# A change to a kernel

A Trainium2 kernel in raw Bass. Each change is traced through the code before it is run; then its result is given, and at the end why.

## The inputs

From the reference program:

~~~python
kernel_name = 'mk_macaron_d1_jaxref_r8_235b13'
~~~

The reference program's inputs, by name, type and shape:

~~~text
L0_attn_x: float32 [8, 512, 128]
L0_attn_Wq: float32 [128, 1024]
L0_attn_Wk: float32 [128, 1024]
L0_attn_Wv: float32 [128, 1024]
L0_attn_Wproj: float32 [1024, 128]
L0_attn_q_rms_w: float32 [64]
L0_attn_k_rms_w: float32 [64]
L0_attn_omega: float32 [16]
L0_attn_u: float32 [16, 64]
L0_ffn_W1: float32 [512, 128]
L0_ffn_b1: float32 [512]
L0_ffn_W2: float32 [128, 512]
L0_ffn_b2: float32 [128]
L0_ffn_scale: float32 []
~~~

## The kernel

This version passes the check below. Parts that the changes do not touch are left out, as marked.

~~~python
import math
from contextlib import ExitStack
import concourse.bass as bass
from concourse import mybir
ALU = mybir.AluOpType
ACT = mybir.ActivationFunctionType
AX = mybir.AxisListType
F32 = mybir.dt.float32
F16 = mybir.dt.float16
BF16 = mybir.dt.bfloat16
P = 128
LN_EPS = 1e-5
RMS_EPS = 1e-5
U_EPS = 1e-6
W_UP = 64.0
QKV_UP = 16.0
MASKED = -60000.0
EXP_SET = "natural_log_exp_and_others"
LAST, THIS, NEXT = -1, 0, 1
# ... lines 20 to 39 stand in the diff
     ("yt", 3, THIS), ("v", 0, 1, NEXT), ("gate", 0, NEXT), ("t", 0, NEXT), ("t", 1, NEXT)],
    [("s", 9, THIS), ("pl", 9, THIS), ("gr", 0, NEXT), ("pv", 8, THIS), ("t", 2, NEXT), ("t", 3, NEXT),
     ("h", "c", LAST), ("v", 0, 2, NEXT), ("v", 0, 3, NEXT)],
# ... lines 43 to 49 stand in the diff
     ("qk", 1, 3, NEXT), ("yt", 5, THIS), ("a", 6, NEXT), ("qkn", 1, 2, NEXT), ("qkn", 1, 3, NEXT)],
    [("s", 14, THIS), ("pl", 14, THIS), ("gl", 1, NEXT), ("pv", 13, THIS), ("a", 7, NEXT), ("gate", 1, NEXT)],
    [("s", 15, THIS), ("wp", 2, THIS), ("nm", 0, NEXT), ("yt", 6, THIS), ("pl", 15, THIS), ("t", 4, NEXT),
     ("t", 5, NEXT), ("pv", 14, THIS), ("t", 6, NEXT)],
]
BODY = sum(SLOTS, [])
PART = {
    "lead": [s for s in BODY if s[-1] == NEXT],
    "first": [s for s in BODY if s[-1] != LAST],
    "body": BODY,
    "final": [s for s in BODY if s[-1] != NEXT],
    "tail": [s for s in BODY if s[-1] == LAST],
}
# ... lines 63 to 73 stand in the diff
def macaron(nc: bass.Bass, x, Wq, Wk, Wv, Wproj, q_rms_w, k_rms_w, omega, u, W1, b1, W2, b2, scale, out):
    B, T, C = x.shape
    H, D = u.shape
    HD = H * D
    F = W1.shape[0]
    TB = T // P
    FB = F // P
# ... lines 81 to 86 stand in the diff
    assert units("body") % len(RING) == 0
    REGION = {0: (0, 512), 1: (512, 384), 3: (896, 128), 2: (1024, 256)}
    SCOLS = 1280
    SBANK = [((0,), 0, 512), ((1, 3), 512, 512), ((2,), 1024, 256)]
    with ExitStack() as ctx:
        def sb(name, shape, dt=F32):
            return ctx.enter_context(nc.sbuf_tensor(name, shape, dt))
        def sem(name):
            return ctx.enter_context(nc.semaphore(name))
        ps = ctx.enter_context(nc.psum_tensor("ps", [P, 8, 512], F32))
        Y_BANK = 3
        ident = sb("ident", [P, P])
        ident16 = sb("ident16", [P, P], F16)
        causal16 = sb("causal16", [P, P], F16)
# ... lines 101 to 107 stand in the diff
        wqkv_h = sb("wqkv_h", [P, 3 * HD], F16)
        wqkv_l = sb("wqkv_l", [P, 3 * HD], F16)
        wp_h = sb("wp_h", [P, NP, C], F16)
        wp_l = sb("wp_l", [P, NP, C], F16)
        wu = sb("wu", [P, H])
# ... lines 113 to 120 stand in the diff
        kw = sb("kw", [P, 1])
        qws = sb("qws", [P, 1])
        kws = sb("kws", [P, 1])
        om = sb("om", [P, H])
# ... lines 125 to 129 left out
        x_in = sb("x_in", [P, TB, C])
        x_1 = sb("x_1", [P, TB, C])
        x_att = sb("x_att", [P, TB, C])
        x_2 = sb("x_2", [P, TB, C])
        x_out = sb("x_out", [P, TB, C])
        NORMS = ("a", "att", "c")
        stats = {n: sb(f"stats_{n}", [P, TB, 6]) for n in NORMS}
        mv = {n: sb(f"mv_{n}", [P, TB, 2]) for n in NORMS}
        veps = {n: sb(f"veps_{n}", [P, TB]) for n in NORMS}
        lnv = {n: sb(f"lnv_{n}", [P, TB]) for n in NORMS}
        rstd = {n: sb(f"rstd_{n}", [P, TB]) for n in NORMS}
        z = {n: sb(f"z_{n}", [P, TB, C]) for n in ("a", "att")}
# ... lines 142 to 150 stand in the diff
        hid = sb("hid", [P, FB, T])
        hid_l = sb("hid_l", [P, FB, T], F16)
        sq = sb("sq", [P, 2, 2, 512])
        ss = sb("ss", [P, TB, 2 * HH])
        ssl = sb("ssl", [P, TB, 2 * HH])
        rs = sb("rs", [P, TB, 2 * HH])
        qkn = sb("qkn", [P, 2, HH // 2, TB * P])
        v_buf = sb("v_buf", [P, 2 * TB * H * (D + 1)], F16)
        v_hl = v_buf[:, :].rearrange("p (a t h n) -> p a t h n", a=2, t=TB, h=H)
        q1 = sb("q1", [P, H, T], F16)
        k1 = sb("k1", [P, H, T], F16)
        q2 = sb("q2", [P, H, T], F16)
        k2 = sb("k2", [P, H, T], F16)
# ... lines 164 to 169 left out
        gate = sb("gate", [P, TB, HH])
# ... lines 171 to 186 left out
        hid_h = hid[:, :, :].bitcast(BF16)[:, :, 1::2]
# ... lines 188 to 197 left out
        s_wffn = sem("s_wffn")
        s_wload = sem("s_wload")
        s_unit = sem("s_unit")
        s_const = sem("s_const")
        s_icol = sem("s_icol")
        s_rows16 = sem("s_rows16")
# ... lines 204 to 220 left out
        s_grow = sem("s_grow")
        s_mrow = sem("s_mrow")
        s_var = {n: sem(f"s_var_{n}") for n in NORMS}
        s_lnv = {n: sem(f"s_lnv_{n}") for n in NORMS}
# ... lines 225 to 230 stand in the diff
        s_sq = sem("s_sq")
        s_sqsum = sem("s_sqsum")
        s_ssl = sem("s_ssl")
        s_rs = sem("s_rs")
# ... lines 235 to 249 left out
        def row_of(a):
            return a.rearrange("(o n) -> o n", o=1)
        class Part:
            def __init__(self, part, before, rounds=0):
                self.part, self.before, self.rounds = part, before, rounds
# ... lines 255 to 261 stand in the diff
            def bank(self, stage, i=0):
                return ps[:, RING[self.unit(stage, i)[0]], :]
            def room(self, eng, stage, i=0):
                r, uses = self.unit(stage, i)
                if not (isinstance(uses, int) and uses == 0):
                    eng.wait_ge(work_taken[r], uses)
            def full(self, eng, stage, i=0):
                r, uses = self.unit(stage, i)
                eng.wait_ge(work_full[r], uses + 1)
            def taken(self, eng, stage, i=0, then=None):
                r, uses = self.unit(stage, i)
                if then is None or self.unit(then)[0] != r:
                    eng.wait_ge(work_taken[r], uses + 1)
            def filled_by(self, ins, stage, i=0):
                ins.then_inc(work_full[self.unit(stage, i)[0]], 1)
            def taken_by(self, ins, stage, i=0):
                ins.then_inc(work_taken[self.unit(stage, i)[0]], 1)
        def run(eng, do, at_part=None):
            def stages(part, b):
                for s in PART[part.part]:
                    if s[0] in do:
                        do[s[0]](part, s, b + s[-1], *s[1:-1])
            n = units("lead")
            stages(Part("lead", 0), -1)
            stages(Part("first", n), 0)
            n += units("first")
            if at_part:
                at_part("body")
            with eng.Fori(1, B - 1) as b:
                stages(Part("body", n, (b - 1) * (units("body") // len(RING))), b)
            if at_part:
                at_part("final")
            n += (B - 2) * units("body")
            stages(Part("final", n), B - 1)
            stages(Part("tail", n + units("final")), B)
        @block.sync
        def _(sp):
            sp.dma_start(w1ld, W1.rearrange("(a p) n -> p a n", p=P)).then_inc(s_wffn, 16)
# ... lines 300 to 306 stand in the diff
                sp.dma_start(ub, row_of(u.rearrange("h d -> (h d)")).broadcast_to([P, HD])).then_inc(s_wload, 16)
                sp.dma_start(kwb[:, :], row_of(k_rms_w).broadcast_to([P, D])).then_inc(s_wload, 16)
                for i, w in enumerate((Wq, Wk, Wv)):
                    sp.dma_start(wld[:, i * HD:(i + 1) * HD], w).then_inc(s_wload, 16)
                sp.dma_start(wpl, Wproj.rearrange("(a p) n -> p a n", p=P)).then_inc(s_wload, 16)
                for n in range(2):
                    sp.dma_start(qw[n * D:(n + 1) * D, :], q_rms_w.rearrange("(p o) -> p o", o=1)).then_inc(s_unit, 16)
                    sp.dma_start(kw[n * D:(n + 1) * D, :], k_rms_w.rearrange("(p o) -> p o", o=1)).then_inc(s_unit, 16)
                sp.wait_ge(s_rows16, 1)
                sp.dma_start(q1[GROW:GROW + 4, :, :], rows16[0:4, :].unsqueeze(1).broadcast_to([4, H, T])).then_inc(s_rows, 16)
                sp.wait_ge(s_zeros, 1)
                sp.dma_start(k1[MROW:MROW + 1, :, :], rows16[4:5, :].unsqueeze(1).broadcast_to([1, H, T])).then_inc(s_rows, 16)
            def load_x(part, s, b, n):
                if n == "a":
                    if not (isinstance(b, int) and b == 0):
# ... lines 322 to 327 stand in the diff
                        sp.dma_start(dst[:, hf * HH + n:(hf + 1) * HH:2, :],
                                     qkn16[n * D:(n + 1) * D, j, :, lo * T:(lo + 1) * T]).then_inc(done, 16)
                sp.wait_ge(s_hi, b * H + (hf + 1) * HH)
                place(q1[0:D, :, :], 0, 0, s_grow)
                place(k1[0:D, :, :], 1, 0, s_grow)
                part.taken(sp, ("gr", *s[1:]))
                for r in range(4):
                    sp.dma_start(k1[GROW + r:GROW + r + 1, hf * HH:(hf + 1) * HH, :],
# ... lines 336 to 338 left out
                part.taken(sp, ("t", 4 * hf + 3, s[-1]), 1)
                place(q2[D:P, :, :], 0, 1, s_dup)
                place(k2[0:D, :, :], 1, 1, s_dup)
            def max_rows(part, s, b, hf):
                part.taken(sp, s)
                sp.dma_start(q1[MROW:MROW + 1, hf * HH:(hf + 1) * HH, :], nmt[:, :]).then_inc(s_mrow, 16)
            def rows_and_parts(part, s, b, hf):
                gate_rows(part, ("gr", *s[1:]), b, hf)
# ... lines 347 to 357 stand in the diff
            g = nc.gpsimd
            g.memset(ident[:, :], 0.0).then_inc(s_const, 1)
# ... lines 360 to 366 stand in the diff
                   allow_small_or_imprecise_dtypes=True).then_inc(s_icol, 1)
            for t, n in ((rms_eps, RMS_EPS), (half, 0.5)):
                g.memset(t[:, :], n).then_inc(s_const, 1)
# ... lines 370 to 376 stand in the diff
            g.affine_select(out=causal16[:, :], in_=causal16[:, :], compare_op=ALU.is_ge, fill=MASKED, base=0,
# ... lines 378 to 388 stand in the diff
            def gate_weights(part, s, b):
                u3 = ub.rearrange("p (h n) -> p h n", h=H)
                uk3 = uk.rearrange("p (h n) -> p h n", h=H)
                k3 = wld[:, HD:2 * HD].rearrange("p (h n) -> p h n", h=H)
                pool.wait_ge(s_wload, 16 * 6)
                g.tensor_tensor(uk3, k3, u3, ALU.mult).then_inc(s_uk, 1)
                pool.wait_ge(s_uk, 1)
                g.tensor_tensor(uk3, uk3, kwb[:, :].unsqueeze(1).broadcast_to([P, H, D]), ALU.mult).then_inc(s_uk, 1)
# ... lines 397 to 399 left out
            def prepared(part, s, b):
                pool.wait_ge(s_prepared, 1)
            def exponentials_lo(part, s, b, h):
                n = b * H + h
                if not (isinstance(n, int) and n < 2):
                    pool.wait_ge(s_pv, n - 1)
                for j, (_, col, width) in enumerate(SBANK):
                    pool.wait_ge(s_exp, n * 3 + j + 1)
# ... lines 408 to 414 stand in the diff
            def hidden_lo(part, s, b, n):
                for r in range(FB):
                    part.taken(pool, s, r)
                    g.tensor_tensor(hid_l[:, r, :], hid[:, r, :], hid_h[:, r, :], ALU.subtract).then_inc(s_hid_l[n], 1)
            def over_rms(part, s, b, hf, t):
                pool.wait_ge(s_rs, (b * 2 + hf) * TB + t + 1)
                for j in range(2):
                    qk = qkn[:, j, :, t * P:(t + 1) * P].rearrange("p i (h n) -> p i h n", n=D)
                    r = rs[:, t, j * HH:(j + 1) * HH].rearrange("p (i h) -> p i h", h=2)
                    g.tensor_tensor(qk, qk, r.unsqueeze(3).broadcast_to([P, HH // 2, 2, D]), ALU.mult).then_inc(s_qkn, 1)
            run(pool, {"weights": gate_weights, "prepare": length_of_u, "prepared": prepared, "pl": exponentials_lo,
                       "qkn": over_rms, "m": weights_lo, "h": hidden_lo})
        @block.scalar
        def _(act):
# ... lines 429 to 433 left out
            a.activation(om_n[:, :], om_e[:, :], ACT.Ln, bias=1.0).then_inc(s_oml, 1)
            act.wait_ge(s_setup, 1)
            def attention_weights(part, s, b):
                act.wait_ge(s_wload, 16 * 6)
                a.activation(wqkv_h[:, :], wld, ACT.Copy, scale=QKV_UP).then_inc(s_whi, 1)
                a.activation(wp_h[:, :, :], wpl, ACT.Copy, scale=W_UP).then_inc(s_whi, 1)
# ... lines 440 to 451 stand in the diff
                    part.full(act, s, r)
# ... lines 453 to 462 stand in the diff
                    act.wait_ge(s_grow, g * 128)
                    act.wait_ge(s_dup, g * 128)
                blk = g * TB + t
                for j in range(2):
                    part.full(act, s, j)
                    if not (isinstance(blk, int) and blk < 2):
                        act.wait_ge(s_sqsum, (blk - 2) * 2 + j + 1)
                    a.activation(sq[:, t % 2, j, :], part.bank(s, j), ACT.Square).then_inc(s_sq, 1)
                    part.taken_by(a.activation(qkn[:, j, :, t * P:(t + 1) * P],
                                               part.bank(s, j).rearrange("p (i n) -> p i n", n=P), ACT.Copy), s, j)
            def inverse_rms(part, s, b, hf, t):
                blk = (b * 2 + hf) * TB + t
                act.wait_ge(s_sqsum, blk * 2 + 2)
                a.activation(ssl[:, t, :], ss[:, t, :], ACT.Ln, bias=rms_eps[:, :],
                             scale=1.0 / (D * QKV_UP * QKV_UP)).then_inc(s_ssl, 1)
                act.wait_ge(s_ssl, blk + 1)
                a.activation(rs[:, t, :], ssl[:, t, :], ACT.Exp, scale=-0.5).then_inc(s_rs, 1)
            def inverse_root(part, s, b, n):
# ... lines 481 to 483 left out
                a.activation(rstd[n][:, :], lnv[n][:, :], ACT.Exp, scale=-0.5).then_inc(s_rstd[n], 1)
            def gate_softplus(part, s, b, hf):
# ... lines 486 to 488 left out
                a.activation(lgl[:, :, :], lge[:, :, :], ACT.Ln, bias=1.0).then_inc(s_lgl, 1)
            def hi_parts(part, s, b, p):
                for j, w in enumerate((qws, kws)):
                    part.full(act, s, j)
                    a.activation(qkn16[:, j, p % 4, 0:T], part.bank(s, j), ACT.Identity, scale=w[:, :]).then_inc(s_hi, 1)
            def v_hi(part, s, b, j, t):
                part.full(act, s)
                a.activation(v_hl[:, 0, t, j * HH:(j + 1) * HH, 0:D], part.bank(s).rearrange("p (h n) -> p h n", n=D),
                             ACT.Copy).then_inc(s_v_h, 1)
            def exponentials(part, s, b, h):
# ... lines 499 to 501 left out
                for j, (_, col, width) in enumerate(SBANK):
# ... lines 503 to 505 left out
                    c = slice(col, col + width)
                    a.activation(pt[:, h % 2, c], ps[:, j, 0:width], ACT.Exp).then_inc(s_exp, 1)
            def y_hi(part, s, b, p):
# ... lines 509 to 520 stand in the diff
                pe.transpose(ps[:, 1, r * P:(r + 1) * P], w2ld[:, r * P:(r + 1) * P], ident[:, :]).then_inc(s_w12_ps, 1)
            pe.wait_ge(s_setup, 1)
            def prepared(part, s, b):
                pe.wait_ge(s_prepared, 1)
                pe.wait_ge(s_rows, 32)
            def product(dst, ah, al, bh, bl, first=True, last=True):
                pe.matmul(dst, ah, bh, start=first, stop=False)
                pe.matmul(dst, ah, bl, start=False, stop=False)
                return pe.matmul(dst, al, bh, start=False, stop=last)
            def turn(part, s, src):
                part.room(pe, s)
                for t in range(TB):
# ... lines 533 to 575 stand in the diff
                for j in range(2):
                    w = slice(j * HD + hf * 512, j * HD + hf * 512 + 512)
                    c = slice(t * P, (t + 1) * P)
                    part.room(pe, s, j)
                    part.filled_by(product(part.bank(s, j), zt_h["att"][:, c], zt_l["att"][:, c], wqkv_h[:, w],
                                           wqkv_l[:, w]), s, j)
            def project_v(part, s, b, j, t):
                w = slice(2 * HD + j * 512, 2 * HD + j * 512 + 512)
                c = slice(t * P, (t + 1) * P)
                part.room(pe, s)
                part.filled_by(product(part.bank(s), zt_h["att"][:, c], zt_l["att"][:, c], wqkv_h[:, w], wqkv_l[:, w]), s)
            def gate_logits(part, s, b, hf):
                w = slice(hf * HH, (hf + 1) * HH)
                part.room(pe, s)
                for t in range(TB):
                    c = slice(t * P, (t + 1) * P)
                    mm = product(part.bank(s)[:, t * HH:(t + 1) * HH], zt_h["att"][:, c], zt_l["att"][:, c], wu_h[:, w],
                                 wu_l[:, w])
                part.filled_by(mm, s)
            def gate_rows(part, s, b, hf):
                pe.wait_ge(s_gt, b * 2 + hf + 1)
                part.room(pe, s)
                for t in range(TB):
                    mm = pe.transpose(part.bank(s)[0:4 * HH, :].bitcast(F16)[:, t * P:(t + 1) * P],
                                      gt[:, t, :, :].rearrange("p r h -> p (r h)"), ident16[:, :])
                part.filled_by(mm, s)
            def turn_heads(part, s, b, p):
                pe.wait_ge(s_qkn, (b * 2 + p // 4 + 1) * TB * 2)
                for j in range(2):
                    part.room(pe, s, j)
                    for t in range(TB):
                        mm = pe.transpose(part.bank(s, j)[:, t * P:(t + 1) * P],
                                          qkn[:, j, p % 4, t * P:(t + 1) * P], ident[:, :])
                    part.filled_by(mm, s, j)
            def max_scores(part, s, b, h):
                pe.wait_ge(s_grow, (b * 2 + h // HH + 1) * 128)
                for i, blocks in enumerate(((3,), (2, 0), (1,))):
                    part.room(pe, s, i)
                    for ib in blocks:
                        keys = (ib + 1) * P
                        col = 384 if len(blocks) == 2 and ib == 0 else 0
                        dst = part.bank(s, i)[:, col:col + keys]
                        pe.matmul(dst, q1[0:MROW, h, ib * P:keys], k1[0:MROW, h, 0:keys], start=True, stop=False)
                        mm = pe.matmul(dst[:, ib * P:keys], ident16[:, :], causal16[:, :], start=False, stop=True)
                    part.filled_by(mm, s, i)
            def turn_max(part, s, b, hf):
                part.taken(pe, ("a", hf * HH + HH - 1, s[-1]), 2, then=s)
                part.room(pe, s)
                for t in range(TB):
                    mm = pe.transpose(part.bank(s)[0:HH, :].bitcast(F16)[:, t * P:(t + 1) * P],
                                      negm[:, t, hf * HH:(hf + 1) * HH], ident16[:, :])
                part.filled_by(mm, s)
            def scores(part, s, b, h):
# ... lines 629 to 632 left out
                for j, (blocks, first, _) in enumerate(SBANK):
                    if not (isinstance(n, int) and n == 0):
                        pe.wait_ge(s_exp, (n - 1) * 3 + j + 1)
                    for kb in blocks:
                        col, width = REGION[kb]
                        dst = ps[:, j, col - first:col - first + width]
# ... lines 639 to 641 left out
                        mm = pe.matmul(dst[:, 0:P], ident16[:, :], causal_t16[:, :], start=False, stop=True)
                    mm.then_inc(s_s_ps, 1)
            def weighted(part, s, b, h):
# ... lines 645 to 652 left out
                for ib in range(TB):
                    dst = ps[:, Y_BANK, ib * (D + 1):(ib + 1) * (D + 1)]
                    for kb in range(ib + 1):
                        col = REGION[kb][0] + (ib - kb) * P
                        c = slice(col, col + P)
                        mm = product(dst, pt_h[:, h % 2, c], pt_l[:, h % 2, c], v_hl[:, 0, kb, h, :], v_hl[:, 1, kb, h, :],
                                     kb == 0, kb == ib)
                mm.then_inc(s_pv, 1)
            def turn_y(part, s, b, p):
                pe.wait_ge(s_y, b * H + 2 * p + 2)
                turn(part, s, lambda t: ytok[:, p % 2, t, :])
            def project_out(part, s, b, i):
                part.taken(pe, ("yt", 2 * i + 1, s[-1]), then=s)
                part.room(pe, s)
                for t in range(TB):
                    c = slice(t * P, (t + 1) * P)
                    for n in range(2):
# ... lines 670 to 678 stand in the diff
        def _(dve):
            d = nc.vector
            steps = {"n": 0, "start": None}
            PER_ITERATION = 16
            def link(ins, rounds=0):
                steps["n"] += 1
                ins.then_inc(dve_step, 1)
                dve.wait_ge(dve_step, rounds * PER_ITERATION + steps["n"])
# ... lines 687 to 689 left out
                else:
                    assert steps["n"] - steps["start"] == PER_ITERATION, steps
                    steps["n"] = steps["start"] + (B - 2) * PER_ITERATION
# ... lines 693 to 702 stand in the diff
            dve.wait_ge(s_w12_ps, 2 * FB)
            d.tensor_scalar(w1s[:, :], ps[:, 0, :], W_UP, None, ALU.mult)
            d.tensor_scalar(w2s[:, :], ps[:, 1, :], W_UP, None, ALU.mult).then_inc(s_setup, 1)
            dve.wait_ge(s_setup, 1)
# ... lines 707 to 713 stand in the diff
                link(d.tensor_tensor(usq, ub, ub, ALU.mult))
                d.tensor_reduce(om_n[:, :], usq.rearrange("p (h n) -> p h n", h=H), AX.X, ALU.add).then_inc(s_usq, 1)
                dve.wait_ge(s_whi, 1)
                d.scalar_tensor_tensor(wqkv_l[:, :], wld, QKV_UP, wqkv_h[:, :], ALU.mult, ALU.subtract)
                dve.wait_ge(s_whi, 2)
                d.scalar_tensor_tensor(wp_l[:, :, :], wpl, W_UP, wp_h[:, :, :], ALU.mult, ALU.subtract)
                d.tensor_scalar(qws[:, :], qw[:, :], 1.0 / (math.sqrt(D) * QKV_UP), None, ALU.mult)
                d.tensor_scalar(kws[:, :], kw[:, :], 1.0 / QKV_UP, None, ALU.mult)
                dve.wait_ge(s_uk, 2)
                d.tensor_reduce(wu[:, :], uk.rearrange("p (h n) -> p h n", h=H), AX.X, ALU.add)
                dve.wait_ge(s_unorm, 1)
                link(d.tensor_scalar(un[:, :], un[:, :], U_EPS, None, ALU.max))
                link(d.reciprocal(un[:, :], un[:, :]))
                link(d.scalar_tensor_tensor(wu[:, :], wu[:, :], W_UP / math.sqrt(D), un[:, :], ALU.mult, ALU.mult))
                link(d.tensor_copy(wu_h[:, :], wu[:, :]))
                d.tensor_tensor(wu_l[:, :], wu[:, :], wu_h[:, :], ALU.subtract)
# ... lines 730 to 732 left out
            def statistics(part, s, b, n):
                src = {"a": x_in, "att": x_1, "c": x_2}[n]
# ... lines 735 to 737 left out
                for t in range(TB):
                    ins = d.bn_stats(stats[n][:, t, :], src[:, t, :])
                link(ins, r)
                d.memset(veps[n][:, :], LN_EPS)
                for t in range(TB):
                    ins = d.bn_aggr(mv[n][:, t, :], stats[n][:, t, :])
                link(ins, r)
                d.tensor_tensor(veps[n][:, :], mv[n][:, :, 1], veps[n][:, :], ALU.add).then_inc(s_var[n], 1)
            def rounds(b, s):
                return 0 if isinstance(b, int) else b - s[-1] - 1
            def normalize(part, s, b, n):
                src = {"a": x_in, "att": x_1, "c": x_2}[n]
                dve.wait_ge(s_rstd[n], b + 1)
                for t in range(TB):
# ... lines 752 to 787 stand in the diff
                part.taken_by(d.scalar_tensor_tensor(dst[:, :, :].rearrange("p t c -> p (t c)"), part.bank(s),
                                                     1.0 / (W_UP * QKV_UP), src[:, :, :].rearrange("p t c -> p (t c)"),
                                                     ALU.mult, ALU.add), s)
                part.taken(dve, s)
            def square_sums(part, s, b, hf, t):
                blk = (b * 2 + hf) * TB + t
                for j in range(2):
                    dve.wait_ge(s_sq, blk * 2 + j + 1)
                    d.tensor_reduce(ss[:, t, j * HH:(j + 1) * HH], sq[:, t % 2, j, :].rearrange("p (h n) -> p h n", n=D), AX.X,
                                    ALU.add).then_inc(s_sqsum, 1)
            def take_logits(part, s, b, hf):
                r = rounds(b, s)
                part.full(dve, s)
                dve.wait_ge(s_rs, (b * 2 + hf + 1) * TB)
                part.taken_by(d.scalar_tensor_tensor(lg[:, :, :], part.bank(s)[:, 0:TB * HH].rearrange("p (t h) -> p t h", h=HH),
                                                     1.0 / W_UP, rs[:, :, HH:2 * HH], ALU.mult, ALU.mult), s)
# ... lines 804 to 806 left out
            def gates(part, s, b, hf):
# ... lines 808 to 817 left out
                d.tensor_tensor(gt[:, :, 3, :], jgate[:, :, :], gt[:, :, 2, :], ALU.subtract).then_inc(s_gt, 1)
# ... lines 819 to 830 left out
            def maxima(part, s, b, h):
                for i, blocks in enumerate(((3,), (2, 0), (1,))):
                    part.full(dve, s, i)
                    for ib in blocks:
                        col = 384 if len(blocks) == 2 and ib == 0 else 0
                        ins = d.tensor_reduce(negm[:, ib, h:h + 1], part.bank(s, i)[:, col:col + (ib + 1) * P], AX.X, ALU.max,
# ... lines 837 to 844 left out
            def over_sums(part, s, b, h):
# ... lines 846 to 850 left out
                d.tensor_tensor(ytok[:, (h // 2) % 2, :, (h % 2) * D:(h % 2 + 1) * D], y[:, :, 0:D],
                                rden[:, :].unsqueeze(2).broadcast_to([P, TB, D]), ALU.mult).then_inc(s_y, 1)
            def v_lo(part, s, b, j, t):
                part.full(dve, s)
                dve.wait_ge(s_v_h, (b * 2 + j) * TB + t + 1)
                hs = slice(j * HH, (j + 1) * HH)
                part.taken_by(d.tensor_tensor(v_hl[:, 1, t, hs, 0:D], part.bank(s).rearrange("p (h n) -> p h n", n=D),
                                              v_hl[:, 0, t, hs, 0:D], ALU.subtract), s)
            def y_lo(part, s, b, p):
# ... lines 860 to 868 stand in the diff
        "L0_attn_omega", "L0_attn_u", "L0_ffn_W1", "L0_ffn_b1", "L0_ffn_W2", "L0_ffn_b2", "L0_ffn_scale"]
def kernel(**inputs):
    import numpy as np
# ... lines 872 to 885 left out
~~~

## The check

Each version is built for the chip and then run in the instruction-level simulator with its race detector on. The run must end, and the outputs must be finite and agree with the reference within bounds. A version can fail by a data race, a semaphore race, a deadlock, NaN or inf, wrong values, a read of memory that it has not written, or a refusal by the build. The simulator fills memory that was never written with NaN and refuses most reads of bytes that still belong to an earlier tile.

## Change 1, to the kernel above

~~~diff
--- before.py
+++ after.py
@@ -20,20 +20,20 @@
 SLOTS = [
     [("s", 0, THIS), ("ln1", "a", NEXT), ("pl", 0, THIS), ("gr", 1, THIS), ("pv", 15, LAST), ("ln2", "a", NEXT),
      ("t", 7, THIS), ("v", 1, 0, THIS)],
-    [("s", 1, THIS), ("pl", 1, THIS), ("pv", 0, THIS), ("sel", "a", NEXT), ("v", 1, 1, THIS), ("v", 1, 2, THIS),
+    [("s", 1, THIS), ("pl", 1, THIS), ("pv", 0, THIS), ("zt", "a", NEXT), ("v", 1, 1, THIS), ("v", 1, 2, THIS),
      ("v", 1, 3, THIS)],
-    [("s", 2, THIS), ("pl", 2, THIS), ("rows", 1, THIS), ("m", "a", NEXT), ("pv", 1, THIS), ("zt", "a", NEXT),
+    [("s", 2, THIS), ("pl", 2, THIS), ("rows", 1, THIS), ("m", "a", NEXT), ("pv", 1, THIS),
      ("yt", 7, LAST)],
     [("s", 3, THIS), ("pl", 3, THIS), ("a", 8, THIS), ("pv", 2, THIS), ("a", 9, THIS), ("h", "a", NEXT),
      ("wp", 3, LAST)],
     [("s", 4, THIS), ("pl", 4, THIS), ("a", 10, THIS), ("pv", 3, THIS), ("out", "a", NEXT), ("ln1", "c", LAST),
      ("a", 11, THIS), ("yt", 0, THIS), ("yt", 1, THIS)],
-    [("s", 5, THIS), ("pl", 5, THIS), ("a", 12, THIS), ("wp", 0, THIS), ("back", "a", NEXT), ("pv", 4, THIS),
+    [("s", 5, THIS), ("pl", 5, THIS), ("a", 12, THIS), ("wp", 0, THIS), ("add", "a", NEXT), ("pv", 4, THIS),
      ("ln1", "att", NEXT), ("a", 13, THIS)],
     [("s", 6, THIS), ("pl", 6, THIS), ("ln2", "att", NEXT), ("a", 14, THIS), ("pv", 5, THIS),
      ("zt", "att", NEXT)],
     [("s", 7, THIS), ("pl", 7, THIS), ("a", 15, THIS), ("ln2", "c", LAST), ("qk", 0, 0, NEXT), ("nm", 1, THIS),
-     ("qk", 0, 1, NEXT), ("sel", "c", LAST), ("qkn", 0, 0, NEXT), ("qk", 0, 2, NEXT), ("pv", 6, THIS),
+     ("qk", 0, 1, NEXT), ("qkn", 0, 0, NEXT), ("qk", 0, 2, NEXT), ("pv", 6, THIS),
      ("qkn", 0, 1, NEXT), ("qk", 0, 3, NEXT), ("yt", 2, THIS), ("qkn", 0, 2, NEXT), ("zt", "c", LAST),
      ("qkn", 0, 3, NEXT)],
     [("s", 8, THIS), ("pl", 8, THIS), ("pv", 7, THIS), ("gl", 0, NEXT), ("m", "c", LAST), ("v", 0, 0, NEXT),
@@ -43,7 +43,7 @@
     [("s", 10, THIS), ("pl", 10, THIS), ("wp", 1, THIS), ("pv", 9, THIS), ("out", "c", LAST), ("rows", 0, NEXT),
      ("a", 0, NEXT)],
     [("s", 11, THIS), ("pl", 11, THIS), ("a", 1, NEXT), ("pv", 10, THIS), ("a", 2, NEXT)],
-    [("s", 12, THIS), ("pl", 12, THIS), ("a", 3, NEXT), ("qk", 1, 0, NEXT), ("back", "c", LAST),
+    [("s", 12, THIS), ("pl", 12, THIS), ("a", 3, NEXT), ("qk", 1, 0, NEXT), ("add", "c", LAST),
      ("qk", 1, 1, NEXT), ("yt", 4, THIS), ("pv", 11, THIS), ("qk", 1, 2, NEXT), ("qkn", 1, 0, NEXT),
      ("a", 4, NEXT)],
     [("s", 13, THIS), ("pl", 13, THIS), ("qkn", 1, 1, NEXT), ("pv", 12, THIS), ("a", 5, NEXT),
@@ -63,11 +63,14 @@
 PART["lead"].insert(PART["lead"].index(("m", "a", NEXT)), ("weights", NEXT))
 PART["lead"].insert(PART["lead"].index(("h", "a", NEXT)) + 1, ("prepare", NEXT))
 PART["lead"].insert(PART["lead"].index(("qk", 0, 0, NEXT)), ("prepared", NEXT))
-UNITS = {"zt": 2, "sel": 2, "m": 2, "h": 4, "out": 1, "back": 1, "qk": 2, "gl": 1, "gr": 1, "t": 2, "a": 3, "nm": 1, "v": 1,
-         "yt": 1, "wp": 1}
+UNITS = {"h": 4, "out": 1, "qk": 2, "gl": 1, "gr": 1, "t": 2, "a": 3, "nm": 1, "v": 1, "yt": 1, "wp": 1}
 RING = (4, 5, 6, 7)
+def units_of(s):
+    if s[0] == "zt":
+        return 2 if s[1] == "att" else 1
+    return UNITS.get(s[0], 0)
 def units(part):
-    return sum(UNITS.get(s[0], 0) for s in PART[part])
+    return sum(units_of(s) for s in PART[part])
 def slopes_of(heads):
     start = 2.0 ** (-2.0 ** (-(math.log2(heads) - 3)))
     return [start * start ** i for i in range(heads)]
@@ -81,6 +84,8 @@
     NP = H // 2
     HH = H // 2
     RPT = P // FB
+    LO_ROW = 32
+    FIRST = 1
     GROW = 64
     MROW = 96
     assert C == P and T == 512 and F == 512 and D == 64 and H == 16 and B >= 3
@@ -101,7 +106,6 @@
         causal_t16 = sb("causal_t16", [P, P], F16)
         rms_eps = sb("rms_eps", [P, 1])
         half = sb("half", [P, H])
-        sel = sb("sel", [P, 4, P])
         jcol = sb("jcol", [P, TB])
         w1s = sb("w1s", [P, F])
         w2s = sb("w2s", [P, F])
@@ -113,8 +117,10 @@
         wu_h = sb("wu_h", [P, H], F16)
         wu_l = sb("wu_l", [P, H], F16)
         b1c = sb("b1c", [P, FB])
-        b2c = sb("b2c", [P, 1])
-        b2half = sb("b2half", [P, 1])
+        b2ld = sb("b2ld", [LO_ROW + 1, C])
+        b2cut = sb("b2cut", [LO_ROW + 1, C], F16)
+        b2rows = sb("b2rows", [LO_ROW + 1, TB, C], F16)
+        ones = sb("ones", [LO_ROW + 1, P], F16)
         sc = sb("sc", [P, 1])
         sc_up = sb("sc_up", [P, 1])
         qw = sb("qw", [P, 1])
@@ -142,9 +148,8 @@
         zt_h = {n: sb(f"zt_h_{n}", [P, T], F16) for n in ("a", "att")}
         zt_l = {n: sb(f"zt_l_{n}", [P, T], F16) for n in ("a", "att")}
         z["c"], zt_h["c"], zt_l["c"] = z["a"], zt_h["a"], zt_l["a"]
-        o_ffn = sb("o_ffn", [P, T])
-        od = sb("od", [P, 2, P])
-        ev = sb("ev", [P, 2, F])
+        ev = {n: sb(f"ev_{n}", [P, 2 * FB, C]) for n in ("a", "c")}
+        od = sb("od", [P, 2 * FB])
         weff = sb("weff", [P, 2, F])
         w2_h = sb("w2_h", [P, F], F16)
         w_l = sb("w_l", [P, 2, F], F16)
@@ -225,6 +230,9 @@
         s_rstd = {n: sem(f"s_rstd_{n}") for n in NORMS}
         s_z = {n: sem(f"s_z_{n}") for n in NORMS}
         s_zt_h = {n: sem(f"s_zt_h_{n}") for n in NORMS}
+        s_ev = {n: sem(f"s_ev_{n}") for n in ("a", "c")}
+        s_od = {n: sem(f"s_od_{n}") for n in ("a", "c")}
+        s_weff = {n: sem(f"s_weff_{n}") for n in ("a", "c")}
         s_w2_h = {n: sem(f"s_w2_h_{n}") for n in ("a", "c")}
         s_w_l = {n: sem(f"s_w_l_{n}") for n in ("a", "c")}
         s_hid_l = {n: sem(f"s_hid_l_{n}") for n in ("a", "c")}
@@ -255,7 +263,7 @@
                 self.at, n = {}, 0
                 for s in PART[part]:
                     self.at[s] = n
-                    n += UNITS.get(s[0], 0)
+                    n += units_of(s)
             def unit(self, stage, i=0):
                 n = self.before + self.at[stage] + i
                 return n % len(RING), n // len(RING) + self.rounds
@@ -300,7 +308,8 @@
             sp.dma_start(w2ld, W2).then_inc(s_wffn, 16)
             sp.dma_start(b1c[:, :], b1.rearrange("(a p) -> p a", p=P),
                          allow_slow_non_contiguous=True).then_inc(s_wffn, 16)
-            sp.dma_start(b2c[:, :], b2.rearrange("(p o) -> p o", o=1)).then_inc(s_wffn, 16)
+            for row in (0, LO_ROW):
+                sp.dma_start(b2ld[row:row + 1, :], row_of(b2)).then_inc(s_wffn, 16)
             sp.dma_start(sc[:, :], row_of(scale).broadcast_to([P, 1])).then_inc(s_wffn, 16)
             sp.dma_start(om[:, :], row_of(omega).broadcast_to([P, H])).then_inc(s_wffn, 16)
             def load_weights(part, s, b):
@@ -322,6 +331,13 @@
                         sp.wait_ge(s_var["att"], b)
                     sp.dma_start(x_in[:, :, :], x[b].rearrange("(t p) c -> p t c", p=P) if isinstance(b, int) else
                                  x[bass.ds(b, 1)].rearrange("o (t p) c -> p (o t) c", p=P)).then_inc(s_x, 16)
+            def spread_even_tokens(part, s, b, n):
+                if n == "att":
+                    return
+                sp.wait_ge(s_z[n], b * TB + 1)
+                for r in range(2 * FB):
+                    row = FIRST + 2 * r
+                    sp.dma_start(ev[n][:, r, :], z[n][row:row + 1, 0, :].unsqueeze(1).broadcast_to([1, P, C])).then_inc(s_ev[n], 16)
             def place_operands(part, s, b, hf):
                 def place(dst, j, lo, done):
                     for n in range(2):
@@ -347,11 +363,11 @@
                 copy_parts(part, s, b, hf)
             def store(part, s, b, n):
                 if n == "c":
-                    part.taken(sp, s)
+                    part.taken(sp, ("out", *s[1:]))
                     sp.dma_start(out[b].rearrange("(t p) c -> p t c", p=P) if isinstance(b, int) else
                                  out[bass.ds(b, 1)].rearrange("o (t p) c -> p (o t) c", p=P),
                                  x_out[:, :, :]).then_inc(s_out, 16)
-            run(sp, {"weights": load_weights, "ln1": load_x, "rows": place_operands, "nm": max_rows, "back": store})
+            run(sp, {"weights": load_weights, "ln1": load_x, "ln2": spread_even_tokens, "rows": place_operands, "nm": max_rows, "add": store})
             sp.wait_ge(s_out, 16 * B)
         @block.gpsimd
         def _(pool):
@@ -360,7 +376,6 @@
             g.memset(ident16[:, :], 0.0).then_inc(s_const, 1)
             g.memset(causal16[:, :], 0.0).then_inc(s_const, 1)
             g.memset(causal_t16[:, :], 0.0).then_inc(s_const, 1)
-            g.memset(sel[:, :, :], 0.0).then_inc(s_const, 1)
             g.iota(jcol[:, :], [[P, TB]], base=-(T // 2), channel_multiplier=1,
                    allow_small_or_imprecise_dtypes=True).then_inc(s_const, 1)
             g.iota(icol, [[-1, T]], base=T // 2, channel_multiplier=0,
@@ -370,7 +385,7 @@
             for h, s in enumerate(slopes_of(H)):
                 last = g.memset(slopes[:, h:h + 1], s)
             last.then_inc(s_const, 1)
-            pool.wait_ge(s_const, 5)
+            pool.wait_ge(s_const, 4)
             for m in (ident, ident16):
                 g.affine_select(out=m[:, :], in_=m[:, :], compare_op=ALU.not_equal, fill=1.0, base=0,
                                 pattern=[[-1, P]], channel_multiplier=1).then_inc(s_const, 1)
@@ -378,11 +393,7 @@
                             pattern=[[-1, P]], channel_multiplier=1).then_inc(s_const, 1)
             g.affine_select(out=causal_t16[:, :], in_=causal_t16[:, :], compare_op=ALU.is_ge, fill=MASKED, base=0,
                             pattern=[[1, P]], channel_multiplier=-1).then_inc(s_const, 1)
-            for n, first in enumerate((2, 10, 1, 9)):
-                s = sel[:, n, :].rearrange("p (r e) -> p r e", r=FB)
-                g.affine_select(out=s, in_=s, compare_op=ALU.not_equal, fill=1.0, base=-first,
-                                pattern=[[-2, FB], [1000, RPT]], channel_multiplier=1).then_inc(s_const, 1)
-            pool.wait_ge(s_const, 17)
+            pool.wait_ge(s_const, 12)
             g.memset(k1[D:P, :, :], 0.0).then_inc(s_zeros, 1)
             pool.wait_ge(s_zeros, 1)
             pool.wait_ge(s_setup, 1)
@@ -408,7 +419,7 @@
                     c = slice(col, col + width)
                     g.tensor_tensor(pt_l[:, h % 2, c], pt[:, h % 2, c], pt_h[:, h % 2, c], ALU.subtract).then_inc(s_pt_l, 1)
             def weights_lo(part, s, b, n):
-                part.taken(pool, s, 0)
+                pool.wait_ge(s_weff[n], b * 2 + 1)
                 g.tensor_tensor(w_l[:, 0, :], weff[:, 0, :], w1_h, ALU.subtract).then_inc(s_w_l[n], 1)
                 pool.wait_ge(s_w2_h[n], b + 1)
                 g.tensor_tensor(w_l[:, 1, :], weff[:, 1, :], w2_h[:, :], ALU.subtract).then_inc(s_w_l[n], 1)
@@ -440,12 +451,13 @@
             def prepared(part, s, b):
                 act.wait_ge(s_prepared, 1)
             def zt_hi(part, s, b, n):
-                for i in range(2):
+                width = T // units_of(s)
+                for i in range(units_of(s)):
                     part.full(act, s, i)
-                    a.activation(zt_h[n][:, i * 2 * P:(i + 1) * 2 * P], part.bank(s, i)[:, 0:2 * P],
+                    a.activation(zt_h[n][:, i * width:(i + 1) * width], part.bank(s, i)[:, 0:width],
                                  ACT.Copy).then_inc(s_zt_h[n], 1)
             def w2_hi(part, s, b, n):
-                part.taken(act, s, 1)
+                act.wait_ge(s_weff[n], b * 2 + 2)
                 a.activation(w2_h[:, :], weff[:, 1, :], ACT.Copy).then_inc(s_w2_h[n], 1)
             def gelu(part, s, b, n):
                 for r in range(FB):
@@ -453,10 +465,6 @@
                     part.taken_by(a.activation(hid[:, r, :], part.bank(s, r), ACT.Gelu, bias=b1c[:, r:r + 1],
                                                scale=1.0 / W_UP), s, r)
                 act.preload_act_table_set(EXP_SET)
-            def ffn_out(part, s, b, n):
-                part.full(act, s)
-                part.taken_by(a.activation(o_ffn[:, :], part.bank(s), ACT.Identity, bias=b2half[:, :],
-                                           scale=0.5 / W_UP), s)
             def take_qk(part, s, b, hf, t):
                 g = b * 2 + hf
                 if t == 0 and not (isinstance(g, int) and g == 0):
@@ -509,12 +517,12 @@
                 part.full(act, s)
                 a.activation(y_h[:, p % 2, :], part.bank(s), ACT.Copy).then_inc(s_y_h, 1)
             run(act, {"weights": attention_weights, "prepared": prepared, "ln1": inverse_root, "qkn": inverse_rms, "zt":
-                      zt_hi, "m": w2_hi, "h": gelu, "out": ffn_out, "qk": take_qk, "gate": gate_softplus, "t": hi_parts,
+                      zt_hi, "m": w2_hi, "h": gelu, "qk": take_qk, "gate": gate_softplus, "t": hi_parts,
                       "v": v_hi, "s": exponentials, "yt": y_hi})
         @block.tensor
         def _(pe):
-            pe.wait_ge(s_const, 17)
-            pe.wait_ge(s_wffn, 16 * 6)
+            pe.wait_ge(s_const, 12)
+            pe.wait_ge(s_wffn, 16 * 7)
             for r in range(FB):
                 pe.transpose(ps[:, 0, r * P:(r + 1) * P], w1ld[:, r, :], ident[:, :]).then_inc(s_w12_ps, 1)
             for r in range(FB):
@@ -533,43 +541,31 @@
                     mm = pe.transpose(part.bank(s)[:, t * P:(t + 1) * P], src(t), ident[:, :])
                 part.filled_by(mm, s)
             def zt(part, s, b, n):
-                for i in range(2):
-                    pe.wait_ge(s_z[n], b * TB + 2 * i + 2)
+                blocks = TB // units_of(s)
+                for i in range(units_of(s)):
+                    pe.wait_ge(s_z[n], b * TB + (i + 1) * blocks)
                     part.room(pe, s, i)
-                    for t in range(2):
-                        mm = pe.transpose(part.bank(s, i)[:, t * P:(t + 1) * P], z[n][:, 2 * i + t, :], ident[:, :])
+                    for t in range(blocks):
+                        mm = pe.transpose(part.bank(s, i)[:, t * P:(t + 1) * P], z[n][:, blocks * i + t, :], ident[:, :])
                     part.filled_by(mm, s, i)
-            def adapter_vectors(part, s, b, n):
-                pe.wait_ge(s_z[n], b * TB + 1)
-                for i in range(2):
-                    part.room(pe, s, i)
-                    for f in range(2):
-                        mm = pe.matmul(part.bank(s, i)[:, f * P:(f + 1) * P], sel[:, 2 * i + f, :], z[n][:, 0, :],
-                                       start=True, stop=True)
-                    part.filled_by(mm, s, i)
-            def adapter_blocks(part, s, b, n):
-                for i in range(2):
-                    part.taken(pe, ("sel", *s[1:]), i, then=s)
-                for i in range(2):
-                    part.room(pe, s, i)
-                    part.filled_by(pe.matmul(part.bank(s, i), od[:, i, :], ev[:, i, :], start=True, stop=True), s, i)
             def hidden(part, s, b, n):
                 pe.wait_ge(s_w_l[n], (b + 1) * 2)
-                part.taken(pe, ("zt", *s[1:]), 1, then=s)
+                part.taken(pe, ("zt", *s[1:]), 0, then=s)
                 for r in range(FB):
                     c = slice(r * P, (r + 1) * P)
                     part.room(pe, s, r)
                     part.filled_by(product(part.bank(s, r), w1_h[:, c], w_l[:, 0, c], zt_h[n][:, :], zt_l[n][:, :]), s, r)
             def ffn_out(part, s, b, n):
                 part.room(pe, s)
+                pe.matmul(part.bank(s), ones[:, :], b2rows[:, :, :].rearrange("p t c -> p (t c)"), start=True, stop=False)
                 for r in range(FB):
                     pe.wait_ge(s_hid_l[n], b * FB + r + 1)
-                    c = slice(r * P, (r + 1) * P)
-                    mm = product(part.bank(s), w2_h[:, c], w_l[:, 1, c], hid_h[:, r, :], hid_l[:, r, :], r == 0, r == FB - 1)
+                    w = slice(r * P, (r + 1) * P)
+                    for t in range(TB):
+                        c = slice(t * P, (t + 1) * P)
+                        mm = product(part.bank(s)[:, c], hid_h[:, r, c], hid_l[:, r, c], w2_h[:, w], w_l[:, 1, w], False,
+                                     r == FB - 1)
                 part.filled_by(mm, s)
-            def ffn_back(part, s, b, n):
-                part.taken(pe, ("out", *s[1:]), then=s)
-                turn(part, s, lambda t: o_ffn[:, t * P:(t + 1) * P])
             def project_qk(part, s, b, hf, t):
                 if (hf, t) == (0, 0):
                     part.taken(pe, ("zt", "att", s[-1]), 1, then=s)
@@ -670,9 +666,7 @@
                         mm = product(part.bank(s)[:, c], y_h[:, n, c], y_l[:, n, c], wp_h[:, 2 * i + n, :],
                                      wp_l[:, 2 * i + n, :], n == 0, n == 1)
                 part.filled_by(mm, s)
-            run(pe, {"prepared": prepared, "zt": zt, "sel": adapter_vectors, "m": adapter_blocks, "h": hidden, "out":
-                     ffn_out, "back": ffn_back,
-                     "qk": project_qk, "v": project_v, "gl": gate_logits, "gr": gate_rows,
+            run(pe, {"prepared": prepared, "zt": zt, "h": hidden, "out": ffn_out, "qk": project_qk, "v": project_v, "gl": gate_logits, "gr": gate_rows,
                      "t": turn_heads, "a": max_scores, "nm": turn_max, "s": scores, "pv": weighted, "yt": turn_y,
                      "wp": project_out})
         @block.vector
@@ -693,10 +687,16 @@
             link(d.memset(rows16[0:5, :], 1.0))
             dve.wait_ge(s_icol, 1)
             d.tensor_copy(rows16[0:2, :], icol[0:2, :])
-            d.memset(ev[:, :, :], 0.0)
+            d.memset(ones[:, :], 1.0)
+            d.memset(b2rows[:, :, :], 0.0)
             d.memset(q1[D:P, :, :], 0.0).then_inc(s_rows16, 1)
-            dve.wait_ge(s_wffn, 16 * 6)
-            d.tensor_scalar(b2half[:, :], b2c[:, :], 0.5, None, ALU.mult)
+            dve.wait_ge(s_wffn, 16 * 7)
+            dve.wait_ge(s_rows16, 1)
+            top, low = slice(0, 1), slice(LO_ROW, LO_ROW + 1)
+            d.tensor_scalar(b2rows[top, :, :], b2ld[top, :].unsqueeze(1).broadcast_to([1, TB, C]), W_UP, None, ALU.mult)
+            link(d.tensor_scalar(b2cut[low, :], b2ld[low, :], W_UP, None, ALU.mult))
+            d.scalar_tensor_tensor(b2rows[low, :, :], b2ld[low, :].unsqueeze(1).broadcast_to([1, TB, C]), W_UP,
+                                   b2cut[low, :].unsqueeze(1).broadcast_to([1, TB, C]), ALU.mult, ALU.subtract)
             d.tensor_scalar(sc_up[:, :], sc[:, :], W_UP, None, ALU.mult)
             link(d.tensor_scalar(om_e[:, :], om[:, :], -1.0, None, ALU.mult))
             d.tensor_tensor(om_n[:, :], om[:, :], om_e[:, :], ALU.min).then_inc(s_omn, 1)
@@ -707,7 +707,7 @@
             def attention_weights(part, s, b):
                 dve.wait_ge(s_oml, 2)
                 link(d.scalar_tensor_tensor(om[:, :], om[:, :], 0.0, om_n[:, :], ALU.max, ALU.add))
-                dve.wait_ge(s_const, 17)
+                dve.wait_ge(s_const, 12)
                 link(d.tensor_tensor(om[:, :], om[:, :], slopes[:, :], ALU.mult))
                 dve.wait_ge(s_wload, 16 * 6)
                 dve.wait_ge(s_unit, 64)
@@ -752,36 +752,37 @@
                     d.tensor_scalar(z[n][:, t, :], src[:, t, :], mv[n][:, t, 0:1], rstd[n][:, t:t + 1], ALU.subtract,
                                     ALU.mult).then_inc(s_z[n], 1)
             def zt_lo(part, s, b, n):
-                for i in range(2):
-                    c = slice(i * 2 * P, (i + 1) * 2 * P)
+                width = T // units_of(s)
+                for i in range(units_of(s)):
+                    c = slice(i * width, (i + 1) * width)
                     part.full(dve, s, i)
-                    dve.wait_ge(s_zt_h[n], b * 2 + i + 1)
-                    part.taken_by(d.tensor_tensor(zt_l[n][:, c], part.bank(s, i)[:, 0:2 * P], zt_h[n][:, c], ALU.subtract), s, i)
-            def adapter_factors(part, s, b, n):
-                part.full(dve, s, 0)
-                part.taken_by(d.tensor_copy(od[:, :, :].rearrange("p a n -> p (a n)"), part.bank(s, 0)[:, 0:2 * P]), s, 0)
-                part.full(dve, s, 1)
+                    if n != "att":
+                        odd = part.bank(s, i)[:, FIRST + 1:FIRST + 1 + 4 * FB].rearrange("p (r two) -> p r two", two=2)[:, :, 0]
+                        d.tensor_scalar(od[:, :], odd, sc_up[:, :], None, ALU.mult).then_inc(s_od[n], 1)
+                    dve.wait_ge(s_zt_h[n], b * units_of(s) + i + 1)
+                    part.taken_by(d.tensor_tensor(zt_l[n][:, c], part.bank(s, i)[:, 0:width], zt_h[n][:, c], ALU.subtract), s, i)
+            def adapted_weights(part, s, b, n):
+                dve.wait_ge(s_od[n], b + 1)
+                dve.wait_ge(s_ev[n], (b + 1) * 16 * 2 * FB)
                 for r in range(FB):
-                    rows = slice(r * RPT, (r + 1) * RPT)
-                    d.tensor_copy(ev[rows, 0, r * P:(r + 1) * P], part.bank(s, 1)[rows, 0:P])
-                    dst = ev[rows, 1, :].rearrange("p (k r q) -> p k r q", k=FB, r=FB)[:, :, r, :]
-                    ins = d.tensor_copy(dst, part.bank(s, 1)[rows, P:2 * P].rearrange("p (q k) -> p k q", k=FB))
-                part.taken_by(ins, s, 1)
-            def adapted_weights(part, s, b, n):
-                for i, w in enumerate((w1s, w2s)):
-                    part.full(dve, s, i)
-                    part.taken_by(d.scalar_tensor_tensor(weff[:, i, :], part.bank(s, i), sc_up[:, :], w[:, :], ALU.mult,
-                                                         ALU.add), s, i)
+                    c = slice(r * C, (r + 1) * C)
+                    ins = d.scalar_tensor_tensor(weff[:, 0, c], ev[n][:, r, :], od[:, r:r + 1], w1s[:, c], ALU.mult, ALU.add)
+                ins.then_inc(s_weff[n], 1)
+                for r in range(FB):
+                    def part_of(w):
+                        return w.rearrange("p (k r q) -> p k r q", k=FB, r=FB)[:, :, r, :]
+                    ins = d.scalar_tensor_tensor(part_of(weff[:, 1, :]), ev[n][:, FB + r, :].rearrange("p (q k) -> p k q", k=FB),
+                                                 od[:, FB + r:FB + r + 1], part_of(w2s[:, :]), ALU.mult, ALU.add)
+                ins.then_inc(s_weff[n], 1)
             def add_ffn(part, s, b, n):
                 src, dst = {"a": (x_in, x_1), "c": (x_2, x_out)}[n]
+                out = ("out", *s[1:])
                 if n == "c" and not (isinstance(b, int) and b == 0):
                     dve.wait_ge(s_out, 16 * b)
-                add(part, s, src, dst)
-            def add(part, s, src, dst):
-                part.full(dve, s)
-                part.taken_by(d.tensor_tensor(dst[:, :, :].rearrange("p t c -> p (t c)"), part.bank(s),
-                                              src[:, :, :].rearrange("p t c -> p (t c)"), ALU.add), s)
-                part.taken(dve, s)
+                part.full(dve, out)
+                part.taken_by(d.scalar_tensor_tensor(dst[:, :, :].rearrange("p t c -> p (t c)"), part.bank(out), 0.5 / W_UP,
+                                                     src[:, :, :].rearrange("p t c -> p (t c)"), ALU.mult, ALU.add), out)
+                part.taken(dve, out)
             def add_attention(part, s, b, i):
                 src, dst = x_1 if i == 0 else x_att, x_2 if i == NP // 2 - 1 else x_att
                 part.full(dve, s)
@@ -860,9 +861,8 @@
                 part.full(dve, s)
                 dve.wait_ge(s_y_h, b * NP + p + 1)
                 part.taken_by(d.tensor_tensor(y_l[:, p % 2, :], part.bank(s), y_h[:, p % 2, :], ALU.subtract), s)
-            run(dve, {"prepare": attention_weights, "ln1": statistics, "ln2": normalize, "zt": zt_lo, "sel":
-                      adapter_factors, "m": adapted_weights,
-                      "back": add_ffn, "wp": add_attention, "qk": square_sums,
+            run(dve, {"prepare": attention_weights, "ln1": statistics, "ln2": normalize, "zt": zt_lo,
+                      "m": adapted_weights, "add": add_ffn, "wp": add_attention, "qk": square_sums,
                       "gl": take_logits, "gate": gates, "gr": take_gate_rows, "t": lo_parts, "a": maxima,
                       "nm": take_max_rows, "pv": over_sums, "v": v_lo, "yt": y_lo}, at_part)
 _INS = ["L0_attn_x", "L0_attn_Wq", "L0_attn_Wk", "L0_attn_Wv", "L0_attn_Wproj", "L0_attn_q_rms_w", "L0_attn_k_rms_w",
~~~

### Trace

1. Hunks in order.
   - SLOTS: drops `sel` and `back`, moves `("zt","a")` to slot 1, adds `("add","a")` in slot 5 and `("add","c")` in slot 12.
   - UNITS/`units_of`: `zt` takes 1 unit for a and c, 2 for att; `sel`, `m`, `back` take none; `add` has none.
   - Constants LO_ROW, FIRST; buffers: `sel`, `b2c`, `b2half`, `o_ffn` go; `b2ld`, `b2cut`, `b2rows`, `ones`, `ev` per norm and `od[P,8]` come.
   - Semaphores `s_ev`, `s_od`, `s_weff` added; `Part` uses `units_of`.
   - Sync: two b2 row loads, `spread_even_tokens`, store keyed on `out`.
   - Pool: sel setup removed, counts 4 and 12; `weights_lo` waits `s_weff`.
   - ACT: `zt_hi` widths, `w2_hi` wait, `ffn_out` removed.
   - PE: `zt` blocks, `sel`/`m`/`back` stages removed, `ffn_out` swaps operands and adds a bias matmul.
   - DVE: b2 rows, `zt_lo` with `od`, new `adapted_weights`, `add_ffn` reading the `out` bank.

2. Does the ring assertion still hold? Body units drop by 2 (`zt` a, c), 4 (`sel`), 4 (`m`) and 2 (`back`), in all 12. Since 12 is a multiple of 4, `units("body") % len(RING) == 0` keeps holding.

3. Do the setup counts fit? Pool increments: 4 memsets, jcol, two of `rms_eps`/`half`, one for slopes, then two identities and two causal selects: 4+1+2+1+4 = 12. The sync queue issues w1ld, w2ld, b1c, two b2ld rows, sc, om: 7 transfers, matching `16 * 7`. Both close.

4. Are the bias rows written before use? `b2rows` is zeroed, then `dve.wait_ge(s_rows16, 1)` follows the later q1 memset's increment. Rows 0 and 32 are then filled, the low one after the linked `b2cut`. `ones` spans the same 33 partitions. The inputs of the subtracting instruction both start at partition 32, so the two-quadrant case of the Trainium skill's Vector engine page is not met. PE waits `s_setup`, incremented far later on DVE. The split sums to 64*b2, and `0.5 / W_UP` gives half of it.

5. Does the bias matmul's start flag harm the sums? It covers all 512 columns with `start=True`; all later products use False, so they add. One accumulation start per bank is consistent with the Trainium skill's PSUM page.

6. Can the `ev` broadcast race? The DMA waits `s_z[n] >= b*TB+1`, so block 0 of z is written. `adapted_weights` waits `(b+1)*16*8`, eight full transfers per batch. z is shared by a and c, but DVE's `m` waits for the DMA before its later `ln2` of the other norm: `m a` is slot 2 and `ln2 c` slot 7; `m c` is slot 8 and the next `ln2 a` slot 0. That closes it.

7. Is the odd-token read of PSUM ordered with ACT? `zt_lo` now reads `odd` after `part.full` and before `dve.wait_ge(s_zt_h[n], ...)`. ACT's `zt_hi` reads the same bank after its own `part.full`. Two reads are unordered; the skill's PSUM page says ACT and DVE reads of one bank and quadrant do collide on hardware. No bytes are changed by either, so a detector of memory races need not report it. This stays a possible B finding.

8. Who frees the bank of `out`? Before, ACT's `ffn_out` took it with `part.taken_by(...)` in the same slot. Now only DVE's `add_ffn` does: `part.taken_by(d.scalar_tensor_tensor(... part.bank(out) ...), out)`, run at the `add` stage, a slot or more later. Which units are assigned between `out` and `add`?
   - In the lead part, `out` is unit 5 (zt 0, h 1–4), and `add` follows with no unit stage between. It closes there.
   - Lead total: zt 1, h 4, out 1, zt att 2, qk 16, gl 2, v 4, gr 1, t 14 (stages 0–6), a 24 (heads 0–7), nm 1, making 70.

9. In `first`, before 70: slot 0 gives gr 1, t7 2, v 1 (4). Slot 1 gives zt 1, v 3 (8). Slot 2 none, its `yt 7` being LAST. Slot 3 gives a8 3, a9 3, h 4 (18). Slot 4: a10 3 (21), then `out` is unit 70+21 = 91: 91 % 4 = 3, bank 7, uses 22. Next `a 11` takes 92, 93, 94. `yt 0` takes 95: ring 3 again, uses 23.

10. What does PE wait for at `yt 0`? `turn` begins with `part.room(pe, s)`, which is `eng.wait_ge(work_taken[3], 23)`. The 23 takes must include that of unit 91, each unit on the ring being taken once; no later unit on ring 3 can be filled first. So PE waits for `add a`.

11. Can DVE reach `add a`? Its stage order follows the list: slot 4 `("a",11)`, `("yt",0)`, `("yt",1)`, then slot 5 `("a",12)`, `("wp",0)`, `("add","a")`. At `yt 0` it runs `y_lo`, whose first line is `part.full(dve, s)`: `work_full[3] >= 24`. The 24th fill is PE's transpose of `yt 0`, issued after the room wait of step 10. DVE waits on PE, and PE waits on a DVE instruction further down DVE's own queue. Each is an in-order stream, so neither moves. No other engine increments ring 3's taken count for unit 91, since `"out"` has left ACT's table.

12. Is the c path any better? `out c` in slot 10 is followed by `a 0` (three units) and then `a 1`, whose first unit lands on the same bank. DVE's `maxima` for `a 1` waits for it before reaching `add c` in slot 12. The same cycle stands there.

13. Ranking: the cycle of PE room, DVE full and late DVE take is certain on every schedule in the `first` part, with B >= 3. The unordered read pair of step 7 occurs earlier but is only a collision if read against read is reported. The forecast is a deadlock, reached at `yt 0` of batch 0.

Verdict before the run: it deadlocks (chance of passing: 3 in 100).

### Result

The version failed with a data race.

~~~text
PsumBankConflict: PSUM bank conflict (core 0): Activation READ(ps) and the earlier DVE READ(ps) both use PSUM bank 4, partitions 0-31, and nothing orders them: the earlier instruction is DVE instruction #28 and engine Activation is only synchronized with DVE instructions through #27.
Prior Instruction I-7420 : DVE TensorScalarPtr wait:S[work_full0]>=1 out=[dt.float32@od_set:[[8, 128], [1, 8]]] in=[dt.float32@ps_set+2050:[[4096, 128], [2, 8]], dt.float32@sc_up_set:[[1, 128], [1, 1]]] op0=AluOpType.mult reverse0=False op1=AluOpType.bypass reverse1=False apply_transpose=False is_tensor_scalar_addr=False is_scalar_tensor_tensor=False is_tensor_tensor_scan=False negate_second_output=False  update:S[s_od_a]++1
Current Instruction I-1070 : ACT Activation wait:S[work_full0]>=1 out=[dt.float16@zt_h_a_set:[[512, 128], [1, 512]]] in=[dt.float32@ps_set+2048:[[4096, 128], [1, 512]], 0, 1, 0] func=ActivationFunctionType.Copy  update:S[s_zt_h_a]++1
~~~

## Trying a fix

Step 7 found it: DVE #28 (`ps_set+2050`, bank 4 column 2) and ACT I-1070 (`ps_set+2048`) read after the same `work_full0`, unordered. Steps 10 to 12's deadlock remains behind it. Repair: read `odd` after `s_zt_h`; join `out` and `add`, after `wp 0` for x_1.

~~~diff
--- before.py
+++ after.py
@@ -27,7 +27,7 @@
     [("s", 3, THIS), ("pl", 3, THIS), ("a", 8, THIS), ("pv", 2, THIS), ("a", 9, THIS), ("h", "a", NEXT),
      ("wp", 3, LAST)],
-    [("s", 4, THIS), ("pl", 4, THIS), ("a", 10, THIS), ("pv", 3, THIS), ("out", "a", NEXT), ("ln1", "c", LAST),
+    [("s", 4, THIS), ("pl", 4, THIS), ("a", 10, THIS), ("pv", 3, THIS), ("ln1", "c", LAST),
      ("a", 11, THIS), ("yt", 0, THIS), ("yt", 1, THIS)],
-    [("s", 5, THIS), ("pl", 5, THIS), ("a", 12, THIS), ("wp", 0, THIS), ("add", "a", NEXT), ("pv", 4, THIS),
+    [("s", 5, THIS), ("pl", 5, THIS), ("a", 12, THIS), ("wp", 0, THIS), ("out", "a", NEXT), ("add", "a", NEXT), ("pv", 4, THIS),
      ("ln1", "att", NEXT), ("a", 13, THIS)],
     [("s", 6, THIS), ("pl", 6, THIS), ("ln2", "att", NEXT), ("a", 14, THIS), ("pv", 5, THIS),
@@ -41,8 +41,8 @@
     [("s", 9, THIS), ("pl", 9, THIS), ("gr", 0, NEXT), ("pv", 8, THIS), ("t", 2, NEXT), ("t", 3, NEXT),
      ("h", "c", LAST), ("v", 0, 2, NEXT), ("v", 0, 3, NEXT)],
-    [("s", 10, THIS), ("pl", 10, THIS), ("wp", 1, THIS), ("pv", 9, THIS), ("out", "c", LAST), ("rows", 0, NEXT),
+    [("s", 10, THIS), ("pl", 10, THIS), ("wp", 1, THIS), ("pv", 9, THIS), ("out", "c", LAST), ("add", "c", LAST), ("rows", 0, NEXT),
      ("a", 0, NEXT)],
     [("s", 11, THIS), ("pl", 11, THIS), ("a", 1, NEXT), ("pv", 10, THIS), ("a", 2, NEXT)],
-    [("s", 12, THIS), ("pl", 12, THIS), ("a", 3, NEXT), ("qk", 1, 0, NEXT), ("add", "c", LAST),
+    [("s", 12, THIS), ("pl", 12, THIS), ("a", 3, NEXT), ("qk", 1, 0, NEXT),
      ("qk", 1, 1, NEXT), ("yt", 4, THIS), ("pv", 11, THIS), ("qk", 1, 2, NEXT), ("qkn", 1, 0, NEXT),
      ("a", 4, NEXT)],
@@ -757,8 +757,8 @@
                     c = slice(i * width, (i + 1) * width)
                     part.full(dve, s, i)
+                    dve.wait_ge(s_zt_h[n], b * units_of(s) + i + 1)
                     if n != "att":
                         odd = part.bank(s, i)[:, FIRST + 1:FIRST + 1 + 4 * FB].rearrange("p (r two) -> p r two", two=2)[:, :, 0]
                         d.tensor_scalar(od[:, :], odd, sc_up[:, :], None, ALU.mult).then_inc(s_od[n], 1)
-                    dve.wait_ge(s_zt_h[n], b * units_of(s) + i + 1)
                     part.taken_by(d.tensor_tensor(zt_l[n][:, c], part.bank(s, i)[:, 0:width], zt_h[n][:, c], ALU.subtract), s, i)
             def adapted_weights(part, s, b, n):
~~~

The `odd` read now follows ACT's completed read of the bank. With no ring unit between `out` and `add`, DVE takes the bank before PE can need it again. `wp 0` still reads x_1 before `add a` overwrites it, and ring totals and linked steps stay the same. The remaining risks are faults hidden until now: the row broadcasts into `ev`, the operands of the swapped product, or a wait in a left-out line. Chance of passing: 83 in 100.

The patched version stopped with an error in the simulator.

~~~text
RuntimeError: I-2602: start=False matmul into ps outside an open accumulation group in that PSUM bank (none started, already stopped, or the data belongs to another group): missing start=True?
~~~

### A second try, on top of the first

The run no longer reports the bank conflict and stops later, at an accumulation fault that it hid; the first patch changed no matmul. I-2602 adds with `start=False` where the bank of `ps` has no open group. In PE's `ffn_out` the bias matmul opens one group over all 512 columns. At r = 3, `product` receives `r == FB - 1` as its last flag for every t, so the t = 0 product ends with `stop=True`. The first matmul of t = 1 then finds the group already stopped. Change 1's line `r == FB - 1)` set this off. Only the last of the 16 products may stop. A new start for each t would lose the bias and earlier sums. In `max_scores`, one stop on a subset already closes a wider group; `project_out` and `gate_logits` start each column range themselves.

~~~diff
--- before.py
+++ after.py
@@ -565,5 +565,5 @@
                         c = slice(t * P, (t + 1) * P)
                         mm = product(part.bank(s)[:, c], hid_h[:, r, c], hid_l[:, r, c], w2_h[:, w], w_l[:, 1, w], False,
-                                     r == FB - 1)
+                                     r == FB - 1 and t == TB - 1)
                 part.filled_by(mm, s)
             def project_qk(part, s, b, hf, t):
~~~

The one group now stays open through all 48 product matmuls, and its stop comes with the same instruction that increments `work_full`. DVE therefore reads a closed group, as it does in `max_scores`, where a narrower last matmul closes a wider start. The sums are unchanged. What remains at risk is anything after the first `out`: the loop's waits, the late units on the ring and the final comparison, none of which has been reached yet. Chance of passing: 84 in 100.

The patched version passed the check.

The run confirms the patched version as a whole, though it was not run on a chip. The wait move cures the read collision. The `SLOTS` hunks break the cycle by the code's order, but no run reported that deadlock or tested them alone. The patch gives up the overlap of DVE's `odd` read with ACT's, and the placing of other stages between `out` and `add`. The stop hunk leaves the matmuls and their sums as they were. It changes only where the group is declared closed, so that hunk by itself only quiets the check.

## Why change 1 failed

The Trainium skill's PSUM page decides the first fault: two engines may not access one bank and quadrant together, reads against reads included. Before the change, `s_zt_h` preceded `zt_lo`'s only bank read, and `adapter_factors` read `sel` units that ACT did not.

A chip would be harmed if the reads overlap, which their common release makes likely: the page measured a ScalarE read with a VectorE read raising `PSUM_COLLISION`, with wrong data.

For the second message the rule is that a group opened by one `start=True` over a bank takes one `stop=True`, on its last matmul. The older `ffn_out` wrote the whole bank with each product, so `r == FB - 1` picked out that last one. The same PSUM page gives the stop flag no observable effect on hardware, so this fault lies in the declared group, not in the sums.

The trace in hindsight. Step 7 found the exact pair and set it aside: "No bytes are changed by either, so a detector of memory races need not report it." That was an assumption, against the page cited in the same step. Step 13 then ranked the pair below the cycle although it noted that the pair occurs earlier.

The cycle of steps 8 to 12 recounts correctly, but the run stopped first, so that deadlock was never shown. The patched version lacks it: no ring unit stands between `out` and `add` on either path.

Step 5 checked only the start flags, of the bias matmul and of the products. Following the last flag through the new loop over t shows four products at r = 3 that each stop the one group. The first try's forecast named the swapped product's operands as a risk, but not its flags.

To carry over. When one engine's access to a PSUM bank is added beside another engine's, such as a DVE read beside an ACT read released by the same fill, look for a wait, in either direction, that holds the later access until the earlier one has completed. Two unordered reads of one bank and quadrant conflict as well. When a loop is put inside an accumulation group, recheck which matmul carries the stop.
